# A change to a kernel

A Trainium2 kernel in raw Bass. Each change is traced through the code before it is run; then its result is given, and at the end why.

## The inputs

From the reference program:

~~~python
kernel_name = 'mk_flamingo_gated_d1_seqx_r4_0e9701'
~~~

The reference program's inputs, by name, type and shape:

~~~text
x: float32 [8, 256, 256]
ctx_1024: float32 [8, 256, 256]
mask_BxSxS2_ik1: int32 [8, 256, 256]
g_xattn: float32 [1]
g_ffn: float32 [1]
L0_xattn_Wq: float32 [256, 256]
L0_xattn_bq: float32 [256]
L0_xattn_Wk: float32 [256, 256]
L0_xattn_bk: float32 [256]
L0_xattn_Wv: float32 [256, 256]
L0_xattn_bv: float32 [256]
L0_xattn_ln_gamma: float32 [256]
L0_xattn_ln_beta: float32 [256]
L0_ffn_wqkv: float32 [2, 256, 1536]
L0_ffn_q_scale: float32 [2, 64]
L0_ffn_k_scale: float32 [2, 64]
L0_ffn_wo: float32 [2, 512, 256]
L0_ffn_ln_g: float32 [2, 256]
L0_ffn_ln_b: float32 [2, 256]
L0_ffn_w1: float32 [2, 256, 1364]
L0_ffn_b1: float32 [2, 1364]
L0_ffn_w2: float32 [2, 682, 256]
L0_ffn_b2: float32 [2, 256]
~~~

## The kernel

This version passes the check below. Parts that the changes do not touch are left out, as marked.

~~~python
from contextlib import ExitStack
import concourse.bass as bass
from concourse import mybir
P = 128
F32 = mybir.dt.float32
F32R = mybir.dt.float32r
I32 = mybir.dt.int32
ALU = mybir.AluOpType
ACT = mybir.ActivationFunctionType
AX = mybir.AxisListType
NEG = -1.0e30
LN_EPS = 1e-5
L2_EPS2 = 1e-24
HEADS, DH = 8, 64
QK_SCALE = 8.0
FMAX_DMA = 16
def wait(eng, semaphore, value):
    if isinstance(value, int) and value <= 0:
        return
    eng.wait_ge(semaphore, value)
def wait_apart(eng, passed, *waits):
    for semaphore, value in waits:
# ... lines 23 to 29 stand in the diff
    DEPTH = wqkv.shape[0]
    INNER = HEADS * DH
    PAIRS = HEADS // 2
    HID = w2.shape[1]
    HC = (HID + P - 1) // P
    HT = HID - (HC - 1) * P
    hrows = [P] * (HC - 1) + [HT]
    STEPS = DEPTH * NB
    XSCALE = float(D) ** -0.5
    YTC = S + 3
    NS = 3
# ... lines 41 to 44 left out
    with st:
        def sb(name, shape, dt=F32):
            return st.enter_context(nc.sbuf_tensor(name, shape, dt))
        def sem(name):
            return st.enter_context(nc.semaphore(name))
        wqkv_hl = [sb(f"wqkv_{n}", [P, KC, 3 * INNER], F32R) for n in ("hi", "lo")]
        wo_hl = [sb(f"wo_{n}", [P, PAIRS, D], F32R) for n in ("hi", "lo")]
# ... lines 52 to 57 stand in the diff
        tc_sb = [sb(f"tc_sb{l}", [P, T, 2, DH]) for l in range(DEPTH)]
        ts_sb = [sb(f"ts_sb{l}", [P, T, 2, DH]) for l in range(DEPTH)]
        bqk = sb("bqk", [P, 2, KC])
        bv_bc = sb("bv_bc", [P, D])
        gam_bc = sb("gam_bc", [P, D])
        bet_bc = sb("bet_bc", [P, D])
        b2_bc = [sb(f"b2_bc{l}", [P, D]) for l in range(DEPTH)]
        lgb = sb("lgb", [P, DEPTH, 2, KC])
        b1_sb = sb("b1_sb", [P, DEPTH, 2, HC])
# ... lines 67 to 81 left out
        wqkv_raw, wo_raw, w1_raw, w2_raw = (
# ... lines 83 to 94 left out
        sqb = sb("sqb", [P, 2 * INNER])
# ... lines 96 to 99 left out
        qz = sb("qz", [P, HEADS, S])
        kT = sb("kT", [P, PAIRS, S])
        vz = sb("vz", [P, T, PAIRS, 3, DH])
        sm = sb("sm", [P, NS, 3 * P])
        pr = sb("pr", [P, NS, 3 * P])
        pT = sb("pT", [P, 2, 3 * P])
# ... lines 106 to 117 stand in the diff
        u = [sb(f"u_{n}", [P, HC, S], F32R) for n in ("hi", "lo")]
        ps = st.enter_context(nc.psum_tensor("ps", [P, 8, 512], F32))
        def bank(i):
            return ps[:, i, :]
        def halves(i):
            return ps[:, i, :].rearrange("p (t n) -> p t n", t=2)
# ... lines 124 to 129 stand in the diff
            sem(n) for n in ("x_loaded", "c_loaded", "m_loaded", "xres_loaded"))
        xmid_stored, y_stored = sem("xmid_stored"), sem("y_stored")
        stats, var, eps_add, rstd_done = (
            [sem(f"{n}_{k}") for k in ("x", "ctx", "mid")] for n in ("stats", "var", "eps", "rstd"))
        (xn_done, c_tr, xn_tr, cT_done, xnT_done, k_mm, q_mm, v_mm, kT_x, qT_x,
         v_x, s_mm, mb_done, smax, nbx, exp_x, rlx, p_tr, pT_x, ctx_mm, xc_done, tn_done, tg_done,
         xmid_done, xrb_done, y_done_x) = (sem(n) for n in (
# ... lines 137 to 150 stand in the diff
             "gl_done", "u_done", "xb_done", "dn_mm", "yo_done", "res_done"))
        block = st.enter_context(nc.Block())
        def rows(ap):
            return ap.rearrange("(t p) d -> p t d", p=P)
        def flat(t):
# ... lines 156 to 195 left out
        def _(sp):
# ... lines 197 to 202 left out
            sp.dma_start(ident[:], ident_in).then_inc(ident_loaded, 16)
# ... lines 204 to 207 left out
            load_m(0)
            small = [(bqk[:, 0, :], bq.rearrange("(m p) -> p m", p=P)),
                     (bqk[:, 1, :], bk.rearrange("(m p) -> p m", p=P)),
                     (bv_bc[:], bv.partition_broadcast(P)),
                     (gam_bc[:], ln_gamma.partition_broadcast(P)),
# ... lines 213 to 219 stand in the diff
                          (qks[:, l, DH:2 * DH], k_scale[l, :].partition_broadcast(P)),
                          (lgb[:, l, 0, :], ln_g[l, :].rearrange("(k p) -> p k", p=P)),
                          (lgb[:, l, 1, :], ln_b[l, :].rearrange("(k p) -> p k", p=P))]
                for half in range(2):
                    o = half * HID
                    small += [(b1_sb[:, l, half, 0:HC - 1],
                               b1[l, o:o + HID - HT].rearrange("(c p) -> p c", p=P)),
                              (b1_sb[0:HT, l, half, HC - 1:HC],
# ... lines 228 to 231 left out
            def load_layer(l, first):
                wqkv_to, wo_to, w1_to, w2_to = raws(l)
                if first:
                    sp.dma_start(wqkv_to, wqkv[l].rearrange("(k p) n -> p k n", p=P)).then_inc(wa_in, 16)
                    sp.dma_start(wo_to, wo[l].rearrange("(k p) n -> p k n", p=P)).then_inc(wa_in, 16)
# ... lines 237 to 267 left out
            def step(s, la, lf):
# ... lines 269 to 275 left out
                if la is not None:
                    wait(sp, x1_done, s)
                    sp.dma_start(flat(y_res), ystream[s]).then_inc(yres_in, 16)
                    if not (isinstance(s, int) and s == STEPS - 1):
                        wait(sp, y_tr, s + 1)
                        if la == 0:
                            wait(sp, res_stored, 16 * f)
                        else:
                            sp.wait_ge(res_stored, 16 * (s + 2 - NB))
                        sp.dma_start(flat(y_next), ystream[s + 1]).then_inc(ynext_in, 16)
                if lf == 1:
                    sp.wait_ge(res_done, f)
                    sp.dma_start(arena[:, XTILES + 2, :], xmid[f - NB]).then_inc(xm_in, 16)
                if lf is not None:
# ... lines 290 to 303 stand in the diff
        def _(pe):
            mm = nc.tensor.matmul
            def transpose_rows(src, b):
                for k in range(KC):
                    for t in range(T):
                        last = nc.tensor.transpose(bank(b)[:, k * S + t * P:k * S + t * P + P],
                                                   src[:, t, k * P:(k + 1) * P], ident[:])
                return last
            def split_product(out, lhsT, rhs, start, stop):
                for i, (a, b) in enumerate(((0, 0), (0, 1), (1, 0))):
                    last = mm(out, lhsT(a), rhs(b), start=(start and i == 0), stop=(stop and i == 2))
                return last
            pe.wait_ge(ident_loaded, 16)
            def project_T(w, src, b, done):
                for m in range(KC):
                    for k in range(KC):
                        last = mm(bank(b)[:, m * S:(m + 1) * S], w[:, k, m * P:(m + 1) * P],
                                  src[:, k, :], start=(k == 0), stop=(k == KC - 1))
                last.then_inc(done, 1)
            def turn(b, project, finish, ahead):
                if project:
# ... lines 325 to 336 left out
                    for t in range(T):
                        for k in range(KC):
                            last = mm(bank(4)[:, t * D:(t + 1) * D], cT[:, k, t * P:(t + 1) * P],
                                      wv_sb[:, k, :], start=(k == 0), stop=(k == KC - 1))
                    last.then_inc(v_mm, 1)
                if finish:
                    pe.wait_ge(exp_x, T * b)
                    wait(pe, pT_x, b - 1)
                    for kt in range(T):
                        for qt in range(T):
                            last = nc.tensor.transpose(bank(6)[:, kt * S + qt * P:kt * S + qt * P + P],
# ... lines 348 to 353 left out
                if finish:
# ... lines 355 to 357 left out
                    for qt in range(T):
                        for kt in range(T):
                            last = mm(bank(7)[:, qt * D:(qt + 1) * D], xpT[:, kt, qt * P:(qt + 1) * P],
                                      xv[:, kt, :], start=(kt == 0), stop=(kt == T - 1))
                    last.then_inc(ctx_mm, 1)
                if project:
                    pe.wait_ge(kT_x, KC * (b + 1))
                    pe.wait_ge(qT_x, KC * (b + 1))
                    wait(pe, smax, T * b)
                    for qt in range(T):
                        for k in range(KC):
                            last = mm(bank(5)[:, qt * S:(qt + 1) * S], xqT[:, k, qt * P:(qt + 1) * P],
                                      xkT[:, k, :], start=(k == 0), stop=(k == KC - 1))
                    last.then_inc(s_mm, 1)
            run_x(pe, turn)
# ... lines 373 to 387 stand in the diff
                            else:
                                pe.wait_ge(v_done, T * s + t)
                        if t == 0 and isinstance(s, int) and s in (0, NB):
                            pe.wait_ge(w_ready, PIECES * la + j + 1)
                        o = bank(i + j) if j < 2 else bank(2)
                        for k in range(KC):
                            c0 = k * YTC - k + t * P
                            last = split_product(o, lambda a: yT[a][:, c0:c0 + P],
                                                 lambda a: wqkv_hl[a][:, k, j * INNER:(j + 1) * INNER],
                                                 k == 0, k == KC - 1)
                        if j:
                            last.then_inc((None, qk_mm, v_mm2)[j], 1)
# ... lines 400 to 406 stand in the diff
                        pe.wait_ge(o_done, PAIRS * s)
                    else:
                        pe.wait_ge(u_raw, HC * f + c - 1)
                    for half in range(2):
                        o = half * HID + c * P
                        for k in range(KC):
                            last = split_product(ps[0:r, i, half * S:(half + 1) * S],
                                                 lambda a: w1_hl[a][:, k, o:o + r], lambda a: hT[a][:, k, :],
                                                 k == 0, k == KC - 1)
                    last.then_inc(up_mm, 1)
                def tr_heads(t):
                    i = 0 if t == 0 else 3
                    pe.wait_ge(sq_done, T * s + t + 1)
                    for j in range(2):
                        pe.wait_ge((sum_done, ks_done)[j], T * s + t + 1)
                        for c in range(PAIRS):
                            last = nc.tensor.transpose(bank(i + j)[:, c * P:(c + 1) * P],
# ... lines 424 to 426 left out
                def scores(h):
                    b = bank(h % NS)
                    if h >= NS:
                        pe.wait_ge(mx_done, T * (HEADS * s + h - NS + 1))
                    mm(b[:, 0:P], qz[:, h, 0:P], kT[:, h // 2, 0:P], start=True, stop=True)
                    mm(b[:, P:3 * P], qz[:, h, P:S], kT[:, h // 2, :], start=True, stop=True)\
                        .then_inc(s_mm2, 1)
# ... lines 434 to 441 left out
                def weighted(h):
# ... lines 443 to 445 left out
                    if j == 0:
                        if pair < 2:
                            if lf is not None:
                                pe.wait_ge(u_done, HC * s)
# ... lines 450 to 452 left out
                    mm(b[:, 0:S], v[0], pT[:, h % 2, P:3 * P], start=(j == 0), stop=False)
                    mm(b[:, P:S], v[1], pT[:, h % 2, 0:P], start=False, stop=(j == 1)).then_inc(pv_mm, 1)
                def down(n):
                    t, c = n // HC, n % HC
                    if n == 0:
                        pe.wait_ge(u_done, HC * s)
                    last = split_product(bank(7)[:, t * D:(t + 1) * D], lambda a: u[a][:, c, t * P:(t + 1) * P],
# ... lines 460 to 473 stand in the diff
                    tr_heads(0)
                if F:
                    up(2)
                    up(3)
                if A:
                    tr_heads(1)
                if F:
                    for c in range(4, HC):
                        up(c)
                if A:
                    pe.wait_ge(q_done, 2 * T * (s + 1))
                    pe.wait_ge(k_done, T * (s + 1))
                    pe.wait_ge(v_done, T * (s + 1))
                    for h in range(NS):
                        scores(h)
# ... lines 489 to 502 stand in the diff
                        pe.wait_ge(ynext_in, 16 * (s + 2))
                        pe.wait_ge(mx_done, T * HEADS * (s + 1))
                        transpose_rows(y_next, 0).then_inc(y_tr, 1)
                if F:
                    while n < T * HC:
                        down(n)
                        n += 1
                if A:
                    pe.wait_ge(o_done, PAIRS * (s + 1))
                    if isinstance(s, int) and s in (0, NB):
                        pe.wait_ge(w_ready, PIECES * la + FIRST)
                    for t in range(T):
                        for c in range(PAIRS):
                            last = split_product(bank(2)[:, t * D:(t + 1) * D],
# ... lines 517 to 522 stand in the diff
            A = nc.scalar.activation
            act.wait_ge(cst_in, 16 * 7)
            A(tg[:], g_in[:], ACT.Tanh).then_inc(tanh_done, 1)
            def high_parts(l, first):
# ... lines 527 to 532 stand in the diff
                def projected(i):
                    mm_done, done, dst, j = ((k_mm, kT_x, xkT, 1), (q_mm, qT_x, xqT, 0))[i]
                    act.wait_ge(mm_done, b + 1)
                    wait(act, s_mm, b)
                    for m in range(KC):
                        A(dst[:, m, :], halves(2 + i)[:, m, :], ACT.Identity,
                          bias=bqk[:, j, m:m + 1]).then_inc(done, 1)
                if project:
                    act.wait_ge(c_tr, b + 1)
                    wait(act, v_mm, b)
                    A(cT, halves(0), ACT.Copy).then_inc(cT_done, 1)
                    act.wait_ge(xn_tr, b + 1)
                    wait(act, q_mm, b)
                    A(xnT, halves(1), ACT.Copy).then_inc(xnT_done, 1)
# ... lines 547 to 565 left out
            def step(s, la, lf):
                f = s - 1
                def squares(t):
                    act.wait_ge(qk_mm, T * s + t + 1)
                    wait(act, ss_done, T * s + t)
                    i = 0 if t == 0 else 3
                    A(sqb[:].rearrange("p (a n) -> p a n", a=2), ps[:, i:i + 2, :], ACT.Square)\
                        .then_inc(sq_done, 1)
                def values(t):
                    act.wait_ge(v_mm2, T * s + t + 1)
                    wait(act, pv_mm, HEADS * s)
                    A(vz[:, t, :, 0:3:2, :], bank(2).rearrange("p (a j d) -> p a j d", a=PAIRS, j=2),
                      ACT.Copy).then_inc(v_done, 1)
                def gelu(c):
# ... lines 580 to 582 left out
                    A(gl[0:r, c % 2, :], ps[0:r, 5 + c % 2, S:2 * S], ACT.Gelu,
                      bias=b1_sb[0:r, lf, 1, c:c + 1]).then_inc(gl_done, 1)
                def heads_T(t):
# ... lines 586 to 595 left out
                    A(kT[:, :, t * P:(t + 1) * P], bank(i + 1).rearrange("p (c n) -> p c n", c=PAIRS),
                      ACT.Copy).then_inc(k_done, 1)
                def exps(h):
                    act.wait_ge(nb_done, HEADS * s + h + 1)
                    if h >= NS:
                        act.wait_ge(pt_tr, HEADS * s + h - NS + 1)
                    wait(act, rl_done, HEADS * s)
                    for t, (a, b) in enumerate(((0, P), (P, 3 * P))):
                        A(pr[:, h % NS, a:b], sm[:, h % NS, a:b], ACT.Exp, bias=nb[:, h, t:t + 1],
                          scale=rn8[:, t, h:h + 1], accum_out=ls[:, h, t:t + 1]).then_inc(e_done, 1)
                def probs_T(h):
                    act.wait_ge(pt_tr, HEADS * s + h + 1)
                    wait(act, pv_mm, HEADS * s + h - 1)
                    A(pT[:, h % 2, :], bank(3 + h % 2)[:, 0:3 * P], ACT.Copy).then_inc(pT_done, 1)
                def heads_out(pair):
                    act.wait_ge(pv_mm, HEADS * s + 2 * pair + 2)
                    wait(act, wo_mm, s)
                    A(oT[0][:, pair, :], bank(5 + pair % 2)[:, 0:S], ACT.Copy).then_inc(o_high, 1)
# ... lines 614 to 628 stand in the diff
                    heads_T(0)
                if lf is not None:
                    gelu(2)
                    gelu(3)
                if la is not None:
                    heads_T(1)
                if lf is not None:
                    for c in range(4, HC):
# ... lines 637 to 653 left out
        def _(dve):
            V = nc.vector
            for part in yT:
                V.memset(part[:].bitcast(F32), 0.0).then_inc(zeros_set, 1)
            V.memset(qz[:], 0.0).then_inc(zeros_set, 1)
# ... lines 659 to 665 stand in the diff
            def statistics(kind, n, values):
                for t in range(T):
                    V.bn_stats(xst[:, kind, t, :], values[:, t, :]).then_inc(stats[kind], 1)
                for t in range(T):
                    wait_apart(dve, dve_passed, (stats[kind], T * n + t + 1))
                    V.bn_aggr(xmv[:, kind, t, :], xst[:, kind, t, :]).then_inc(var[kind], 1)
            def normalised(kind, n, dst, src, done):
                dve.wait_ge(rstd_done[kind], n + 1)
                for t in range(T):
                    V.tensor_scalar(dst[:, t, :], src[:, t, :], xmv[:, kind, t, 0:1], xrs[:, kind, t:t + 1],
                                    ALU.subtract, ALU.mult).then_inc(done, 1)
            def turn(b, project, finish, ahead):
                if project:
                    dve.wait_ge(m_loaded, 16 * (b + 1))
                    wait(dve, smax, T * b)
                    V.tensor_scalar(mbias, m_in, 0, NEG, ALU.is_equal, ALU.mult).then_inc(mb_done, 1)
# ... lines 682 to 711 left out
                if project:
                    wait_apart(dve, dve_passed, (s_mm, b + 1),
                                               (mb_done, b + 1),
                                               (exp_x, T * b))
                    for t in range(T):
                        V.tensor_tensor_reduce(xs[:, t, :], halves(5)[:, t, :], mbias[:, t, :], 1.0, NEG,
                                               ALU.add, ALU.max, xmx[:, t:t + 1]).then_inc(smax, 1)
                    dve.wait_ge(smax, T * (b + 1))
                    V.tensor_scalar(xnb[:], xmx[:], -XSCALE, None, ALU.mult).then_inc(nbx, 1)
# ... lines 721 to 723 left out
                if project:
                    dve.wait_ge(exp_x, T * (b + 1))
                    wait(dve, xc_done, T * b)
                    V.reciprocal(xrl[:], xl[:]).then_inc(rlx, 1)
            def low_parts(l, first):
# ... lines 729 to 734 stand in the diff
                V.tensor_tensor(lo, halves(0), hi.bitcast(F32), ALU.subtract).then_inc(yT_done, 1)
            dve.wait_ge(x_loaded, 16)
            statistics(0, 0, x_in)
            normalised(0, 0, xn, x_in, xn_done)
            dve.wait_ge(cst_in, 16 * 7)
            dve.wait_ge(tanh_done, 1)
            V.tensor_scalar(gam_bc[:], gam_bc[:], tg[:, 0:1], None, ALU.mult).then_inc(prep_done, 1)
            V.tensor_scalar(bet_bc[:], bet_bc[:], tg[:, 0:1], None, ALU.mult).then_inc(prep_done, 1)
            dve.wait_ge(prep_done, 2)
            run_x(dve, turn, lambda: low_parts(0, True))
            dve.wait_ge(cst2_in, CONSTS)
            H = DH // 2
            for l in range(DEPTH):
                sc = qks[:, l, :].rearrange("p (a d) -> p a d", a=2).unsqueeze(1).to_broadcast([P, T, 2, DH])
                cos, sin = (rtab[:, :, i, :].rearrange("p t (a d) -> p t a d", a=2) for i in range(2))
                V.tensor_tensor(tc_sb[l][:], cos, sc, ALU.mult).then_inc(prep_done, 1)
                V.tensor_tensor(ts_sb[l][:, :, :, 0:H], sin[:, :, :, 0:H], sc[:, :, :, H:DH],
                                ALU.mult).then_inc(prep_done, 1)
# ... lines 753 to 757 left out
            def step(s, la, lf):
                f = s - 1
                def norms(t):
                    dve.wait_ge(sq_done, T * s + t + 1)
                    wait(dve, rn_done, T * (s - 1) + t + 1 if not isinstance(s, int) or s else 0)
                    V.tensor_reduce(ss[:, t, :], sqb[:].rearrange("p (h d) -> p h d", d=DH), AX.X,
                                    ALU.add).then_inc(ss_done, 1)
                def rotate(t):
                    i = 0 if t == 0 else 3
                    wait(dve, qk_tr, 2 * (T * (s - 1) + t + 1) if not isinstance(s, int) or s else 0)
                    wait(dve, sum_done, T * s + t)
                    qk = ps[:, i:i + 2, :].rearrange("p a (h d) -> p a h d", d=DH)
                    a1, a2 = (b.rearrange("p (a h d) -> p a h d", a=2, d=DH) for b in (t1[:, t, :], t2))
                    tc = tc_sb[la][:, t].unsqueeze(2).to_broadcast([P, 2, HEADS, DH])
                    ts = ts_sb[la][:, t].unsqueeze(2).to_broadcast([P, 2, HEADS, DH])
                    V.tensor_tensor(a1, qk, tc, ALU.mult)
                    V.tensor_tensor(a2[:, :, :, 0:H], qk[:, :, :, H:DH], ts[:, :, :, 0:H], ALU.mult)
                    V.tensor_tensor(a2[:, :, :, H:DH], qk[:, :, :, 0:H], ts[:, :, :, H:DH], ALU.mult)\
                        .then_inc(rot_done, 1)
                def add_rotated(t):
                    dve.wait_ge(rot_done, T * s + t + 1)
                    V.tensor_tensor(t1[:, t, :], t1[:, t, :], t2, ALU.add).then_inc(sum_done, 1)
                def scale_keys(t):
                    dve.wait_ge(sum_done, T * s + t + 1)
                    dve.wait_ge(rn_done, T * s + t + 1)
                    kh = t1[:, t, INNER:2 * INNER].rearrange("p (h d) -> p h d", d=DH)
# ... lines 784 to 797 stand in the diff
                    wait(dve, u_done, HC * f + c - 1)
                    r = hrows[c]
                    full = u_full[0:r, c % 2, :]
                    V.scalar_tensor_tensor(full, ps[0:r, 5 + c % 2, 0:S], b1_sb[0:r, lf, 0, c:c + 1],
                                           gl[0:r, c % 2, :], ALU.add, ALU.mult).then_inc(u_raw, 1)
                    dve.wait_ge(u_raw, HC * f + c + 1)
                    V.tensor_copy(u[0][0:r, c, :], full).then_inc(u_high, 1)
                def low_oT(pair):
                    dve.wait_ge(o_high, PAIRS * s + pair + 1)
                    V.tensor_tensor(oT[1][:, pair, :], bank(5 + pair % 2)[:, 0:S],
                                    oT[0][:, pair, :].bitcast(F32), ALU.subtract).then_inc(o_done, 1)
                def row_max(h):
                    wait_apart(dve, dve_passed, (s_mm2, HEADS * s + h + 1),
                               (e_done, T * (HEADS * s + max(0, h - NS + 1))),
                               (nb_done, HEADS * s))
                    for t, (a, b) in enumerate(((0, P), (P, 3 * P))):
                        V.tensor_tensor_reduce(sm[:, h % NS, a:b], bank(h % NS)[:, a:b], wmask[:, a:b], 1.0,
                                               NEG, ALU.add, ALU.max, mx[:, h, t:t + 1]).then_inc(mx_done, 1)
                    dve.wait_ge(mx_done, T * (HEADS * s + h + 1))
                    dve.wait_ge(rn8_done, 2 * T * (s + 1))
                    V.tensor_tensor(nb[:, h, :], mx[:, h, :], nrn8[:, :, h], ALU.mult).then_inc(nb_done, 1)
                def row_sum(h):
                    dve.wait_ge(e_done, T * (HEADS * s + h + 1))
# ... lines 821 to 856 stand in the diff
                    scale_keys(1)
                if F:
                    for c in range(2, HC):
                        gated(c)
# ... lines 861 to 868 stand in the diff
                            low_oT((h - 4) // 2)
                    low_oT(PAIRS - 2)
                    low_oT(PAIRS - 1)
                    if not (isinstance(s, int) and s == STEPS - 1):
                        low_yT(s + 2)
                if F:
                    dve.wait_ge(dn_mm, s)
                    dve.wait_ge(xb_done, s)
                    wait(dve, res_stored, 16 * f)
                    V.tensor_tensor(yo, halves(7), x1b, ALU.add).then_inc(yo_done if lf else res_done, 1)
                    if lf == 1:
                        dve.wait_ge(yo_done, s - NB)
                        dve.wait_ge(xm_in, 16 * (s - NB))
                        V.scalar_tensor_tensor(yo, yo, tg[:, 1:2], xm_res,
                                               ALU.mult, ALU.add).then_inc(res_done, 1)
# ... lines 884 to 893 stand in the diff
        def _(pool):
            G = nc.gpsimd
            pool.wait_ge(zeros_set, ZEROS)
            def rstd(var, dst, a, b, after_a):
                G.tensor_scalar(dst, var, LN_EPS, 1.0, ALU.add, ALU.mult).then_inc(a, 1)
# ... lines 899 to 917 left out
            def step(s, la, lf):
# ... lines 919 to 936 left out
                def normalise(h):
                    wait_apart(pool, pool_passed, (rl_done, HEADS * s + h + 1))
                    for t, (a, b) in enumerate(((0, P), (P, 3 * P))):
                        G.tensor_scalar(pr[:, h % NS, a:b], pr[:, h % NS, a:b], rl[:, h, t:t + 1], 1.0,
                                        ALU.mult, ALU.mult).then_inc(pn_done, 1)
                if lf is not None:
                    wait_apart(pool, pool_passed, (hbn, T * s),
# ... lines 944 to 947 left out
                if lf is not None:
                    pool.wait_ge(x1_done, s)
                    wait(pool, res_done, f)
                    G.tensor_tensor(x1b, x1[:], b2_bc[lf][:].unsqueeze(1).to_broadcast([P, T, D]),
                                    ALU.add).then_inc(xb_done, 1)
                if la is not None:
                    inverse_norms(1)
                if lf is not None:
                    for c in range(HC):
                        low_u(c)
                if la is not None:
# ... lines 959 to 966 stand in the diff
    inv = (np.float32(1.0) / np.float32(10000.0) ** (half / np.float32(DH))).astype(np.float32)
    t = np.arange(S, dtype=np.float32)
    fr = t[:, None] * inv[None, :]
    base = (half + np.float32(0.4 * DH)) / np.float32(1.4 * DH)
    power = (t - S // 2) / np.float32(64)
    sc = base[None, :].astype(np.float64) ** power[:, None].astype(np.float64)
    cos, sin = np.cos(fr.astype(np.float64)), np.sin(fr.astype(np.float64))
    def both(a, b):
        return np.concatenate([a, b], axis=1)
    tab = np.stack([both(both(cos * sc, cos * sc), both(cos / sc, cos / sc)),
                    both(both(-sin * sc, sin * sc), both(-sin / sc, sin / sc))], axis=1)
    tab = tab.reshape(S // P, P, 2, 2 * DH).transpose(1, 0, 2, 3)
# ... lines 979 to 985 stand in the diff
        'L0_ffn_b1', 'L0_ffn_w2', 'L0_ffn_b2']
def kernel(**inputs):
    import numpy as np
# ... lines 989 to 996 stand in the diff
    out = nc.dram_tensor("out", arrays['x'].shape, F32, kind="ExternalOutput").ap()
    build(nc, *args, out)
    r = run_bass_kernel_spmd(nc, [arrays], core_ids=[0])
    return r.results[0]["out"]
~~~

## The check

Each version is built for the chip and then run in the instruction-level simulator with its race detector on. The run must end, and the outputs must be finite and agree with the reference within bounds. A version can fail by a data race, a semaphore race, a deadlock, NaN or inf, wrong values, a read of memory that it has not written, or a refusal by the build. The simulator fills memory that was never written with NaN and refuses most reads of bytes that still belong to an earlier tile. The race detector takes semaphore waits and drains, with what follows from them, as order. Queue order serves between TensorE's matmuls and transposes, except in the row-tile case below; on another engine it does not order a compute instruction's write after an earlier compute instruction's read, whatever the distance. It also counts as data races, when nothing orders them, two engines on one PSUM bank and 32-partition quadrant, reads included; two matmuls from different row tiles of one tiling mode into one bank and quadrant; and two Pool instructions in which different Q7 cores both read or both write the same 16 partitions, the cores being counted from each operand's start partition. A wait on an engine's compute instruction covers its earlier compute instructions. Most reads of SBUF or PSUM bytes last written under another tensor's name are refused, padding included.

## Change 1, to the kernel above

~~~diff
--- before.py
+++ after.py
@@ -23,7 +23,7 @@
         wait(eng, semaphore, value)
     eng.sem_inc(passed, 1)
 def build(nc, x, ctx_in, mask, g_xattn, g_ffn, Wq, bq, Wk, bk, Wv, bv, ln_gamma, ln_beta,
-          wqkv, q_scale, k_scale, wo, ln_g, ln_b, w1, b1, w2, b2, rot_tab, win_mask, ident_in, out):
+          wqkv, q_scale, k_scale, wo, ln_g, ln_b, w1, b1, w2, b2, rot_tab, win_mask, ident_in, shift_in, out):
     NB, S, D = x.shape
     T = S // P
     KC = D // P
@@ -52,6 +52,7 @@
         w1_hl = [sb(f"w1_{n}", [P, KC, 2 * HID], F32R) for n in ("hi", "lo")]
         w2_hl = [sb(f"w2_{n}", [P, HC, D], F32R) for n in ("hi", "lo")]
         ident = sb("ident", [P, P])
+        shift = sb("shift", [P, 2 * P])
         wmask = sb("wmask", [P, 3 * P])
         rtab = sb("rtab", [P, T, 2, 2 * DH])
         qks = sb("qks", [P, DEPTH, 2 * DH])
@@ -106,12 +107,10 @@
         mx, nb, ls, rl = (sb(n, [P, HEADS, T]) for n in ("mx", "nb", "ls", "rl"))
         oT = [sb(f"oT_{n}", [P, PAIRS, S], F32R) for n in ("hi", "lo")]
         x1 = sb("x1", [P, T, D])
-        hb = sb("hb", [P, T, D])
-        hst = sb("hst", [P, T, 6])
+        hst = sb("hst", [P, T, 2, 6])
         hmv = sb("hmv", [P, T, 2])
         hrs = sb("hrs", [P, T])
         hn = sb("hn", [P, T, D])
-        hT_full = hn[:].rearrange("p t d -> p (t d)").rearrange("p (k n) -> p k n", k=KC)
         hT = [sb(f"hT_{n}", [P, KC, S], F32R) for n in ("hi", "lo")]
         gl = sb("gl", [P, 2, S])
         u_full = sqb[:, 0:2 * S].rearrange("p (i n) -> p i n", i=2)
@@ -124,6 +123,7 @@
         ident_loaded, wx_in, cst_in, cst2_in, wa_in, wb_in = (
             sem(n) for n in ("ident_loaded", "wx_in", "cst_in", "cst2_in", "wa_in", "wb_in"))
         w_high, w_ready = sem("w_high"), sem("w_ready")
+        b1_mm, b1_done, w1_scaled = sem("b1_mm"), sem("b1_done"), sem("w1_scaled")
         zeros_set, tanh_done, prep_done = sem("zeros_set"), sem("tanh_done"), sem("prep_done")
         dve_passed, pool_passed = sem("dve_passed"), sem("pool_passed")
         x_loaded, c_loaded, m_loaded, xres_loaded = (
@@ -137,14 +137,14 @@
              "xn_done", "c_tr", "xn_tr", "cT_done", "xnT_done", "k_mm", "q_mm",
              "v_mm", "kT_x", "qT_x", "v_x", "s_mm", "mb_done", "smax", "nbx", "exp_x", "rlx", "p_tr",
              "pT_x", "ctx_mm", "xc_done", "tn_done", "tg_done", "xmid_done", "xrb_done", "y_done_x"))
-        ynext_in, yres_in, xm_in, h_in, res_stored = (
-            sem(n) for n in ("ynext_in", "yres_in", "xm_in", "h_in", "res_stored"))
-        (y_tr, yT_high, yT_done, qk_mm, v_mm2, sq_done, ss_done, ssc_done, rn_done, rn8_done, rot_done, sum_done,
-         ks_done, v_done, o_high, hT_high, hT_aff, u_raw, u_high, qk_tr, q_done, k_done, s_mm2, mx_done, nb_done, e_done, rl_done,
+        ynext_in, yres_in, xm_in, res_stored = (
+            sem(n) for n in ("ynext_in", "yres_in", "xm_in", "res_stored"))
+        (y_tr, sh_mm, yT_high, yT_done, qk_mm, v_mm2, sq_done, ss_done, ssc_done, rn_done, rn8_done, rot_done, sum_done,
+         ks_done, v_done, o_high, hT_high, u_raw, u_high, qk_tr, q_done, k_done, s_mm2, mx_done, nb_done, e_done, rl_done,
          pn_done, pt_tr, pT_done, pv_mm, o_done, wo_mm, x1_done, hbn_a, hbn, heps, hrstd, hn_done, h_tr,
          hT_done, up_mm, gl_done, u_done, xb_done, dn_mm, yo_done, res_done) = (sem(n) for n in (
-             "y_tr", "yT_high", "yT_done", "qk_mm", "v_mm2", "sq_done", "ss_done", "ssc_done", "rn_done",
-             "rn8_done", "rot_done", "sum_done", "ks_done", "v_done", "o_high", "hT_high", "hT_aff", "u_raw",
+             "y_tr", "sh_mm", "yT_high", "yT_done", "qk_mm", "v_mm2", "sq_done", "ss_done", "ssc_done", "rn_done",
+             "rn8_done", "rot_done", "sum_done", "ks_done", "v_done", "o_high", "hT_high", "u_raw",
              "u_high", "qk_tr", "q_done", "k_done", "s_mm2",
              "mx_done", "nb_done", "e_done", "rl_done", "pn_done", "pt_tr", "pT_done", "pv_mm", "o_done",
              "wo_mm", "x1_done", "hbn_a", "hbn", "heps", "hrstd", "hn_done", "h_tr", "hT_done", "up_mm",
@@ -213,7 +213,7 @@
                      (bet_bc[:], ln_beta.partition_broadcast(P)),
                      (g_in[:, 0:1], g_xattn.partition_broadcast(P)),
                      (g_in[:, 1:2], g_ffn.partition_broadcast(P)),
-                     (wmask[:], win_mask), (rtab[:], rot_tab)]
+                     (shift[:], shift_in), (wmask[:], win_mask), (rtab[:], rot_tab)]
             for l in range(DEPTH):
                 small += [(b2_bc[l][:], b2[l, :].partition_broadcast(P)),
                           (qks[:, l, 0:DH], q_scale[l, :].partition_broadcast(P)),
@@ -290,14 +290,6 @@
                     sp.wait_ge(res_done, s)
                     sp.dma_start(rows(out[f - NB]) if lf else ystream[f + NB].rearrange("p (t d) -> p t d", t=T),
                                  yo).then_inc(res_stored, 16)
-                if la is not None:
-                    sp.wait_ge(x1_done, s + 1)
-                    wait(sp, hn_done, s)
-                    sp.dma_start(hb[:, :, 0:P], x1[:, :, 0:P]).then_inc(h_in, 16)
-                    a = P - 16
-                    sp.dma_start(hb[1:a + 1, :, P:D], x1[0:a, :, P:D]).then_inc(h_in, 16)
-                    sp.dma_start(hb[a + 1:P, :, P:D], x1[a:P - 1, :, P:D]).then_inc(h_in, 16)
-                    sp.dma_start(hb[0:1, 1, P:D], x1[P - 1:P, 0, P:D]).then_inc(h_in, 16)
             run_steps(sp, step)
             sp.wait_ge(res_stored, 16 * STEPS)
         @block.tensor
@@ -373,15 +365,26 @@
             pe.wait_ge(zeros_set, ZEROS)
             pe.wait_ge(ynext_in, 16)
             transpose_rows(y_next, 0).then_inc(y_tr, 1)
+            def bias_products(l):
+                pe.wait_ge(wb_in, 48 * (l + 1))
+                wait(pe, res_done, NB * l)
+                for c in range(HC):
+                    for half in range(2):
+                        o = half * HID + c * P
+                        for k in range(KC):
+                            last = mm(ps[0:hrows[c], 7, half * HC + c:half * HC + c + 1],
+                                      w1_raw[:, k, o:o + hrows[c]], lgb[:, l, 1, k:k + 1],
+                                      start=(k == 0), stop=(k == KC - 1))
+                last.then_inc(b1_mm, 1)
             def step(s, la, lf):
                 f = s - 1
-                def project(t):
+                def project(t, parts):
                     i = 0 if t == 0 else 3
-                    if t == 0:
+                    if t == 0 and 0 in parts:
                         pe.wait_ge(yT_done, s + 1)
-                    else:
+                    elif 0 in parts:
                         wait(pe, pT_done, HEADS * s)
-                    for j in range(3):
+                    for j in parts:
                         if j == 2:
                             if t == 0:
                                 wait(pe, x1_done, s)
@@ -400,7 +403,7 @@
                 def up(c):
                     i, r = 5 + c % 2, hrows[c]
                     if c == 0:
-                        pe.wait_ge(hT_done, KC * s)
+                        pe.wait_ge(hT_done, s)
                         if isinstance(s, int) and s in (1, NB + 1):
                             pe.wait_ge(w_ready, PIECES * (lf + 1))
                     if c < 2:
@@ -460,14 +463,27 @@
                                          lambda a: w2_hl[a][:, c, :], c == 0, c == HC - 1)
                     if n == T * HC - 1:
                         last.then_inc(dn_mm, 1)
+                def shift_rows():
+                    pe.wait_ge(x1_done, s)
+                    wait(pe, res_done, f)
+                    o = bank(7)[:, 0:T * P].rearrange("p (t n) -> p t n", t=T)
+                    mm(o[:, 0, :], shift[:, 0:P], x1[:, 0, P:D], start=True, stop=True)
+                    mm(o[:, 1, :], shift[:, 0:P], x1[:, 1, P:D], start=True, stop=False)
+                    mm(o[:, 1, :], shift[:, P:2 * P], x1[:, 0, P:D], start=False, stop=True).then_inc(sh_mm, 1)
                 A, F = la is not None, lf is not None
                 if A:
-                    project(0)
-                    project(1)
+                    project(0, (0, 1))
+                if F:
+                    shift_rows()
+                if A:
+                    project(0, (2,))
+                    project(1, (0, 1))
                 if F:
                     pe.wait_ge(hn_done, s)
-                    wait(pe, res_done, f)
                     transpose_rows(hn, 7).then_inc(h_tr, 1)
+                if A:
+                    project(1, (2,))
+                if F:
                     up(0)
                     up(1)
                 if A:
@@ -489,14 +505,14 @@
                 n = 0
                 if A:
                     for h in range(HEADS + 1):
+                        if h + NS < HEADS:
+                            scores(h + NS)
                         if h < HEADS:
                             tr_probs(h)
                         if F:
                             while n * (HEADS + 2) < T * HC * (h + 1):
                                 down(n)
                                 n += 1
-                        if h + NS < HEADS:
-                            scores(h + NS)
                         if h:
                             weighted(h - 1)
                     if not (isinstance(s, int) and s == STEPS - 1):
@@ -517,6 +533,8 @@
                                                  lambda a: oT[a][:, c, t * P:(t + 1) * P],
                                                  lambda a: wo_hl[a][:, c, :], c == 0, c == PAIRS - 1)
                     last.then_inc(wo_mm, 1)
+                if isinstance(s, int) and s in (0, NB):
+                    bias_products(la)
             run_steps(pe, step)
         @block.scalar
         def _(act):
@@ -527,6 +545,8 @@
                 act.wait_ge(wa_in if first else wb_in, 16 * (2 if first else 3) * (l + 1))
                 if l:
                     act.wait_ge(wo_mm if first else dn_mm, NB)
+                if not first:
+                    act.wait_ge(w1_scaled, KC * (l + 1))
                 for full, high, low in pieces(l, first):
                     A(high, full, ACT.Copy).then_inc(w_high, 1)
             def turn(b, project, finish, ahead):
@@ -614,15 +634,16 @@
                 if isinstance(s, int) and s == NB:
                     high_parts(1, True)
                 if la is not None:
-                    for t in range(T):
-                        squares(t)
-                        values(t)
+                    squares(0)
+                    values(0)
                 if lf is not None:
                     act.wait_ge(h_tr, s)
                     wait(act, up_mm, HC * f)
-                    for k in range(KC):
-                        A(hT[0][:, k, :], halves(7)[:, k, :], ACT.Identity, scale=lgb[:, lf, 0, k:k + 1],
-                          bias=lgb[:, lf, 1, k:k + 1]).then_inc(hT_high, 1)
+                    A(hT[0][:], halves(7), ACT.Copy).then_inc(hT_high, 1)
+                if la is not None:
+                    squares(1)
+                    values(1)
+                if lf is not None:
                     gelu(0)
                     gelu(1)
                 if la is not None:
@@ -659,7 +680,6 @@
             V.memset(vz[:], 0.0).then_inc(zeros_set, 1)
             for part in u:
                 V.memset(part[:].bitcast(F32), 0.0).then_inc(zeros_set, 1)
-            V.memset(hb[:], 0.0).then_inc(zeros_set, 1)
             V.memset(nhalf[:], -0.5).then_inc(zeros_set, 1)
             for part in w2_hl:
                 V.memset(part[:, HC - 1, :].bitcast(F32), 0.0).then_inc(zeros_set, 1)
@@ -729,6 +749,17 @@
                 for i, (full, high, low) in enumerate(pieces(l, first)):
                     dve.wait_ge(w_high, PIECES * l + (0 if first else FIRST) + i + 1)
                     V.tensor_tensor(low, full, high.bitcast(F32), ALU.subtract).then_inc(w_ready, 1)
+            def fold_affine(l):
+                dve.wait_ge(b1_mm, l + 1)
+                sums = ps[:, 7, 0:2 * HC].rearrange("p (h c) -> p h c", h=2)
+                for r, c in ((P, slice(0, HC - 1)), (HT, slice(HC - 1, HC))):
+                    V.tensor_tensor(b1_sb[0:r, l, :, c], b1_sb[0:r, l, :, c], sums[0:r, :, c],
+                                    ALU.add).then_inc(b1_done, 1)
+                for k in range(KC):
+                    V.tensor_scalar(w1_raw[:, k, :], w1_raw[:, k, :], lgb[:, l, 0, k:k + 1], None,
+                                    ALU.mult).then_inc(w1_scaled, 1)
+                dve.wait_ge(b1_done, 2 * (l + 1))
+                dve.wait_ge(w1_scaled, KC * (l + 1))
             def low_yT(n):
                 dve.wait_ge(yT_high, n)
                 hi, lo = (p[:].rearrange("p (k c) -> p k c", c=YTC)[:, :, 0:S] for p in yT)
@@ -784,14 +815,8 @@
                     rk = rn[:, t, HEADS:2 * HEADS].unsqueeze(2).to_broadcast([P, HEADS, DH])
                     V.tensor_tensor(kh, kh, rk, ALU.mult).then_inc(ks_done, 1)
                 def low_hT():
-                    dve.wait_ge(hT_high, KC * s)
-                    for k in range(KC):
-                        V.tensor_scalar(hT_full[:, k, :], halves(7)[:, k, :], lgb[:, lf, 0, k:k + 1],
-                                        lgb[:, lf, 1, k:k + 1], ALU.mult, ALU.add).then_inc(hT_aff, 1)
-                    for k in range(KC):
-                        dve.wait_ge(hT_aff, KC * f + k + 1)
-                        V.tensor_tensor(hT[1][:, k, :], hT_full[:, k, :], hT[0][:, k, :].bitcast(F32),
-                                        ALU.subtract).then_inc(hT_done, 1)
+                    dve.wait_ge(hT_high, s)
+                    V.tensor_tensor(hT[1][:], halves(7), hT[0][:].bitcast(F32), ALU.subtract).then_inc(hT_done, 1)
                 def gated(c):
                     dve.wait_ge(gl_done, HC * f + c + 1)
                     wait(dve, dn_mm, f)
@@ -821,36 +846,46 @@
                     wait(dve, pn_done, T * HEADS * s)
                     V.reciprocal(rl[:, h, :], ls[:, h, :]).then_inc(rl_done, 1)
                 A, F = la is not None, lf is not None
-                if F:
-                    dve.wait_ge(h_in, 64 * s)
+                def shifted_halves(t):
+                    return (x1[:, t, 0:P], bank(7)[:, t * P:(t + 1) * P])
+                def row_statistics():
+                    dve.wait_ge(sh_mm, s)
                     for t in range(T):
-                        V.bn_stats(hst[:, t, :], hb[:, t, :]).then_inc(hbn_a, 1)
+                        for i, half in enumerate(shifted_halves(t)):
+                            V.bn_stats(hst[:, t, i, :], half).then_inc(hbn_a, 1)
                     wait(dve, heps, f)
                     for t in range(T):
-                        wait_apart(dve, dve_passed, (hbn_a, T * f + t + 1))
-                        V.bn_aggr(hmv[:, t, :], hst[:, t, :]).then_inc(hbn, 1)
-                if isinstance(s, int) and s == NB:
-                    low_parts(1, True)
-                if A:
-                    norms(0)
-                    rotate(0)
-                if F:
+                        wait_apart(dve, dve_passed, (hbn_a, 2 * (T * f + t + 1)))
+                        V.bn_aggr(hmv[:, t, :], hst[:, t, :, :]).then_inc(hbn, 1)
+                def normalise_rows():
                     dve.wait_ge(hrstd, s)
                     wait(dve, h_tr, f)
                     for t in range(T):
-                        last = V.tensor_scalar(hn[:, t, :], hb[:, t, :], hmv[:, t, 0:1], hrs[:, t:t + 1],
-                                               ALU.subtract, ALU.mult)
+                        for i, half in enumerate(shifted_halves(t)):
+                            last = V.tensor_scalar(hn[:, t, i * P:(i + 1) * P], half, hmv[:, t, 0:1],
+                                                   hrs[:, t:t + 1], ALU.subtract, ALU.mult)
                     last.then_inc(hn_done, 1)
+                if isinstance(s, int) and s == NB:
+                    low_parts(1, True)
+                if F:
+                    row_statistics()
+                if A:
+                    norms(0)
+                if F:
+                    normalise_rows()
+                if A:
+                    rotate(0)
+                if F:
+                    low_hT()
                 if A:
                     add_rotated(0)
                     norms(1)
                     scale_keys(0)
                 if F:
-                    low_hT()
+                    gated(0)
                 if A:
                     rotate(1)
                 if F:
-                    gated(0)
                     gated(1)
                 if A:
                     add_rotated(1)
@@ -861,8 +896,10 @@
                 if A:
                     for h in range(NS):
                         row_max(h)
+                    row_sum(0)
                     for h in range(HEADS):
-                        row_sum(h)
+                        if h + 1 < HEADS:
+                            row_sum(h + 1)
                         if h + NS < HEADS:
                             row_max(h + NS)
                         if h >= 4 and h % 2 == 0:
@@ -884,10 +921,11 @@
                 if A:
                     dve.wait_ge(wo_mm, s + 1)
                     dve.wait_ge(yres_in, 16 * (s + 1))
-                    wait(dve, h_in, 64 * s)
+                    wait(dve, hn_done, s)
                     wait(dve, xb_done, s)
                     V.tensor_tensor(x1[:], halves(2), y_res[:], ALU.add).then_inc(x1_done, 1)
                 if isinstance(s, int) and s in (0, NB):
+                    fold_affine(la)
                     low_parts(la, False)
             run_steps(dve, step)
         @block.gpsimd
@@ -959,8 +997,8 @@
                     for h in range(HEADS):
                         normalise(h)
             run_steps(pool, step)
-CONSTS = 16 * 20
-ZEROS = 8 + 2
+CONSTS = 16 * 21
+ZEROS = 7 + 2
 def host_tables(S):
     import numpy as np
     half = np.arange(0, DH, 2, dtype=np.float32)
@@ -979,7 +1017,8 @@
     i, j = np.arange(P)[:, None], np.arange(P)[None, :]
     own, prev = np.where(j <= i, 0.0, NEG), np.where(j >= i, 0.0, NEG)
     return (np.ascontiguousarray(tab, np.float32),
-            np.concatenate([own, prev, own], axis=1).astype(np.float32), np.eye(P, dtype=np.float32))
+            np.concatenate([own, prev, own], axis=1).astype(np.float32), np.eye(P, dtype=np.float32),
+            np.eye(P, 2 * P, 1, dtype=np.float32))
 _INS = ['x', 'ctx_1024', 'mask_BxSxS2_ik1', 'g_xattn', 'g_ffn', 'L0_xattn_Wq', 'L0_xattn_bq', 'L0_xattn_Wk',
         'L0_xattn_bk', 'L0_xattn_Wv', 'L0_xattn_bv', 'L0_xattn_ln_gamma', 'L0_xattn_ln_beta', 'L0_ffn_wqkv',
         'L0_ffn_q_scale', 'L0_ffn_k_scale', 'L0_ffn_wo', 'L0_ffn_ln_g', 'L0_ffn_ln_b', 'L0_ffn_w1',
@@ -989,8 +1028,8 @@
     import concourse.bacc as bacc
     from concourse.bass_utils import run_bass_kernel_spmd
     arrays = {n: np.ascontiguousarray(inputs[n]) for n in _INS}
-    tab, win, eye = host_tables(arrays['x'].shape[1])
-    arrays.update(rot_tab=tab, win_mask=win, identity=eye)
+    tab, win, eye, down = host_tables(arrays['x'].shape[1])
+    arrays.update(rot_tab=tab, win_mask=win, identity=eye, row_shift=down)
     nc = bacc.Bacc("TRN2", target_bir_lowering=False, num_devices=1)
     args = [nc.dram_tensor(n, a.shape, mybir.dt.from_np(a.dtype), kind="ExternalInput").ap()
             for n, a in arrays.items()]
~~~

### Trace

1. The hunks in order.
- `build` gains `shift_in`; SBUF gains `shift` [P, 2P].
- `hb` and `hT_full` go; `hst` becomes [P, T, 2, 6].
- New semaphores are `b1_mm`, `b1_done`, `w1_scaled` and `sh_mm`; `h_in` and `hT_aff` go.
- `small` gains `shift`, and SP loses its four row-shift DMAs.
- PE gains `bias_products` (bank 7, `w1_raw`, `lgb`). `project` is split by parts, `shift_rows` writes bank 7, `up(0)` waits `hT_done` s, and scores move ahead of `tr_probs`.
- ACT waits `w1_scaled` in `high_parts`, and hT high becomes one Copy of bank 7.
- DVE drops one memset, gains `fold_affine` (reads bank 7, writes `b1_sb`, `w1_raw`), and `low_hT` becomes one subtract. Statistics and normalising read `x1` and bank 7, and row sums run one head ahead.
- `CONSTS` becomes 21*16, `ZEROS` becomes 9, and host tables gain `np.eye(P, 2 * P, 1)`.

2. Constants. `small` holds 7 early entries, then mask and table (2), then nine per layer; with two layers that makes 20 late ones, as before. `(shift[:], shift_in)` stands after the seventh entry, so it belongs to the late group: 21. One memset left (`hb`), which matches `7 + 2`. Both closed.

3. Does `shift` reach PE before use? `shift_rows` waits `x1_done` s with s at least 1. DVE increments it only after `dve.wait_ge(cst2_in, CONSTS)`. The same path through `o_done` covers `lgb` in `bias_products`. Closed by that wait.

4. Values of the shift. `shift[i, j]` is 1 at j = i+1. With lhsT = `shift[:, 0:P]`, output row j is x1 row j-1, and row 0 is zero. `shift[:, P:2P]` has its single 1 at i = 127, column 0, so tile 1 row 0 receives tile 0 row 127. This equals the removed DMAs, whose `hb` row 0 was memset to zero. The first matmul on tile 1 has start=True and clears bits over bank 7, but tile 0's group is already complete and only its bits go; the third matmul accumulates on columns the second just set. The Trainium skill's PSUM page states that a `first_mm` clears bits and not data. The values are right.

5. Algebra of the fold. LN output (hn*g + b) @ w1 + b1 becomes hn @ (g*w1) + (b1 + b@w1). `bias_products` uses unscaled `w1_raw`, and `fold_affine` scales only after `dve.wait_ge(b1_mm, l + 1)`. ACT splits it after `act.wait_ge(w1_scaled, KC * (l + 1))`, and DVE's `low_parts` follows the scaling in its own queue with waits on `b1_done` and `w1_scaled`. The tail rows use `0:HT` on both sides, and PE wrote `ps[0:hrows[c], 7, ...]`. Every summed column is written. The source lines of `raws` and `pieces` are left out and nothing is assumed of them.

6. Does any wait cycle appear at s = 0? PE's order is `wo_mm`, then `bias_products(0)`, which needs `wb_in` 48. DVE's order is x1, then `fold_affine`, then `low_parts(0, False)`, which needs ACT's `w_high`, which needs `w1_scaled`. All point backwards. At s = NB, `wait(pe, res_done, NB * l)` is NB, which DVE reaches in step NB with f+1 = NB before `x1`. No cycle in the printed lines.

7. Who owns bank 7 around the fold? Readers and writers over steps 0 and 1:
- PE step 0 end: `bias_products(0)` writes bank 7 columns 0 to 2*HC-1, and increments `b1_mm` to 1.
- DVE step 0 end: `x1_done` becomes 1 on the x1 add; then `fold_affine(0)` waits `b1_mm` 1 and reads `ps[:, 7, 0:2 * HC]` in two adds, incrementing `b1_done`.
- PE step 1: `project(0, (0, 1))`, then `shift_rows`, which writes bank 7 columns 0 to 2P-1.
Question: what makes `shift_rows` wait for the two adds?

8. The waits PE passes in step 1 before that write are these. `project(0, (0, 1))` waits `yT_done` 2; that increment comes from `low_yT(s + 2)` with s = 0, earlier in DVE's step 0 than the x1 add. The test `s in (0, NB)` skips the `w_ready` wait at s = 1. `shift_rows` waits `x1_done` 1, incremented by the instruction before `fold_affine`, and `wait(pe, res_done, f)` with f = 0, which returns at once. Nothing waits `b1_done`, `w1_scaled` or a later `w_ready`. The first PE wait that covers the adds is `pe.wait_ge(w_ready, PIECES * (lf + 1))` in `up(0)`, after `shift_rows`.

9. Could another engine carry the order? PE's only step 1 waits before that write are on DVE increments older than the fold, so ACT's `w1_scaled` wait reaches PE too late. `b1_done` is waited only by DVE itself. `run_steps` is left out, so a barrier between steps cannot be read there; the printed code keeps order by semaphores alone. At s = NB+1 the same shape recurs: `x1_done` NB+1 precedes `fold_affine(1)`, and `res_done` NB precedes it too.

10. The consequence is that PE may write bank 7 on all quadrants while DVE reads it, in the very columns of the sums. The Trainium skill's PSUM page says two engines on one bank and quadrant at once collide, and that software must guard by bank. Reader and writer share bytes as well, and no wait orders them.

11. Remaining places. `normalise_rows` reads bank 7 before `hn_done`, which gates `transpose_rows(hn, 7)`. ACT's copy precedes DVE's subtract through `hT_high` s. `down` follows `u_done`, hence `hT_done`. The x1 overwrite waits `hn_done` s on the same chain as the PE reads (`sh_mm`). Each of these is ordered.

12. Reordered scores. At h = 0 `scores(3)` needs `mx_done` for head 0, already produced by the first three `row_max` calls. `row_sum(h + 1)` needs exps of head h+1, whose max is at most h+2. Middle trip h = 3: `scores(6)` needs the max of head 3, issued at DVE trip 0 after `row_sum(1)`. No stall in the printed lines.

13. Weighing. The single fault found is the unordered pair on bank 7: the `fold_affine` reads in step 0 against the `shift_rows` writes in step 1. A detector that goes by waits should report it whatever the timing. Wrong bias sums could follow, but the race would be met first. The forecast is a data race.

Verdict before the run: it fails with a data race (chance of passing: 6 in 100).

### Result

The version failed with a data race.

~~~text
PsumBankConflict: PSUM bank conflict (core 0): DVE READ(ps) and the earlier PE WRITE(ps) both use PSUM bank 7, partitions 0-31, and nothing orders them: the earlier instruction is PE instruction #435 and engine DVE is only synchronized with PE instructions through #420.
Prior Instruction I-706 :  PE Matmult out=[dt.float32@ps_set+3712:[[4096, 128], [1, 128]]] in=[dt.float32@x1_set+128:[[512, 128], [1, 128]], dt.float32@shift_set+128:[[256, 128], [1, 128]]] start_tensor_calc=False stop_tensor_calc=True tile_size=(128, 128) tile_position=(0, 0)  update:S[sh_mm]++1
Current Instruction I-3918 : DVE TensorTensor wait:S[b1_mm]>=1 out=[dt.float32@b1_sb_set:[[24, 128], [6, 2], [1, 5]]] in=[dt.float32@b1_sb_set:[[24, 128], [6, 2], [1, 5]], dt.float32@ps_set+3584:[[4096, 128], [6, 2], [1, 5]]] op=AluOpType.add  update:S[b1_done]++1
~~~

## Trying a fix

Steps 7 to 10 found it: `I-706`, PE #435 (`sh_mm`), overwrites bank 7 unordered with `fold_affine`'s read `I-3918`; DVE knows PE only through #420. `shift_rows` must wait for `b1_done`. The reordered `gated(0)` similarly lacks order after `norms(1)`, since `u_full` lies in `sqb`.

~~~diff
--- before.py
+++ after.py
@@ -466,4 +466,5 @@
                 def shift_rows():
                     pe.wait_ge(x1_done, s)
+                    pe.wait_ge(b1_done, 2 * (lf + 1))
                     wait(pe, res_done, f)
                     o = bank(7)[:, 0:T * P].rearrange("p (t n) -> p t n", t=T)
@@ -882,4 +883,5 @@
                     norms(1)
                     scale_keys(0)
+                    dve.wait_ge(ss_done, T * (s + 1))
                 if F:
                     gated(0)
~~~

Two `b1_done` increments per layer make counts 2 and 4 cover both folds, which need only earlier PE work, so no cycle forms. The `ss_done` wait restores order that the removed `hT_aff` waits gave: `norms(1)` finishes reading `sqb` before `gated(0)` writes it, and its count is T per attention step. The left-out placement of `high_parts` and layout of `raws` remain the main risks; passing is more likely. Chance of passing: 80 in 100.

The patched version passed the check.

The run confirms that the patched version passes, on the simulator only, not on a chip. It did not test the two waits apart, so the one on `ss_done` is not proven needed. The patch cures the bank 7 fault and keeps the change. It gives up overlap of `shift_rows` with the fold's adds, and the `ss_done` wait also stands in step 0, where no `gated(0)` follows.

## Why change 1 failed

The deciding rule comes from the message and from the PSUM page of the Trainium skill: two engines must not be on one bank and quadrant at once. Before the change bank 7 held no bias sums, so DVE had no such read of it after the x1 add of step 0 or step NB.

That page also says the chip does not stall but raises `PSUM_COLLISION`, and colliding reads mostly return wrong data. The kernel's result on a chip could be wrong if the accesses overlap, and if the first matmul of `shift_rows`, which writes columns 0 to 127, came first, the sums would be lost; not run. The reported matmul writes columns 128 to 255, so that pair shares the bank and quadrant but no bytes.

The trace in hindsight. Steps 7 to 10 decided it, and the result confirms the bank, the pair of engines and the missing order. Step 9 left open a barrier in the unprinted `run_steps`; "nothing orders them" settles that for the reported pair. Step 9's recurrence at NB+1 is not shown by the message, but the wait in the patched version covers it too, with `lf` equal to 1.

One sentence of step 8 is false: it calls the `w_ready` wait in `up(0)` the first PE wait that covers the adds. `pe.wait_ge(hn_done, s)`, ahead of `transpose_rows(hn, 7)`, comes earlier and covers them, because DVE raises `hn_done` in step 1, after the adds. It too stands after `shift_rows`, so the verdict is untouched.

The trace also missed a second place, the write of `u_full` in `gated(0)` over `sqb`. The change moves `low_hT` ahead of `norms(1)`, and no printed wait then orders that write after the read. No run reported this pair; the patched version orders it with the wait on `ss_done`.

To carry over. When a change borrows a PSUM bank for a one-off sum, check that the next access to the same bank and quadrant from another engine is ordered after the sum's last reader, directly or through a chain of waits, and not merely after an earlier instruction on the reader's engine.
